# A change to a kernel

A Trainium2 kernel in Tile for eight cores. Each change is traced through the code before it is run; then its result is given, and at the end why.

## The inputs

From the reference program:

~~~python
kernel_name = 'mk_adaln_ffn_d1_seqx_r8_fa4d2c'
_drawn_inputs = setup_float32
def setup_float32(seed: int=0):
    np.random.seed(seed)
    _w = jnp.asarray
    def _rec_inputs():
        import jax
        import jax.numpy as jnp
        _rk = jax.random.key(0)
        x = -0.000125 + 0.9999 * jax.random.normal(jax.random.fold_in(_rk, 1), (128, 32, 512), jnp.float32)
        _lenS = 32 - jax.random.randint(jax.random.fold_in(_rk, 7), (128,), 0, max(1, 32 // 4) + 1, jnp.int32)
        _lenS2 = 32 - jax.random.randint(jax.random.fold_in(_rk, 8), (128,), 0, max(1, 32 // 4) + 1, jnp.int32)
        cond_128 = 0.0061147 + 1.02565 * jax.random.normal(jax.random.fold_in(_rk, 11), (128, 128), jnp.float32)
        fside_S_0 = -0.022604 + 0.987366 * jax.random.normal(jax.random.fold_in(_rk, 12), (32,), jnp.float32)
        return (x, cond_128, fside_S_0)
    x, cond_128, fside_S_0 = _rec_inputs()
    def _L0_cond_setup():
        import jax, jax.numpy as jnp
        import numpy as np
        from jax import lax
        N, C_IN, L = (32, 32, 512)
        C_OUT, K, GROUPS = (32, 9, 4)
        C_DIM, PAD, STRIDE = (128, 4, 1)
        key = jax.random.key(0)
        k1, k2, k3, k4, k5 = jax.random.split(key, 5)
        x = jax.random.normal(k1, (N, C_IN, L), dtype=jnp.float32)
        c = jax.random.normal(k2, (N, C_DIM), dtype=jnp.float32)
        weight = jax.random.normal(k3, (C_OUT, C_IN // GROUPS, K), dtype=jnp.float32)
        c_weight = jax.random.normal(k4, (C_OUT, C_DIM), dtype=jnp.float32)
        bias = jax.random.normal(k5, (C_OUT,), dtype=jnp.float32)
        return {'x': x, 'c': c, 'weight': weight, 'c_weight': c_weight, 'bias': bias}
    _L0_cond_all = _L0_cond_setup()
    _L0_cond_in = {k: v for k, v in _L0_cond_all.items() if k in ('weight', 'c_weight')}
    del _L0_cond_all
    def _L0_ffn_setup():
        import jax, jax.numpy as jnp
        import numpy as np
        D = 512
        F = 1376
        B, S = (4, 256)
        key = jax.random.key(0)
        k_x, k_g, k_u, k_d = jax.random.split(key, 4)
        scale = 0.02
        return {'x': jax.random.normal(k_x, (B, S, D), dtype=jnp.float32), 'W_gate': jax.random.normal(k_g, (F, D), dtype=jnp.float32) * scale, 'W_up': jax.random.normal(k_u, (F, D), dtype=jnp.float32) * scale, 'W_down': jax.random.normal(k_d, (D, F), dtype=jnp.float32) * scale}
    _L0_ffn_all = _L0_ffn_setup()
    _L0_ffn_in = {k: v for k, v in _L0_ffn_all.items() if k in ('W_gate', 'W_up', 'W_down')}
    del _L0_ffn_all
    return {'x': x, 'cond_128': cond_128, 'fside_S_0': fside_S_0, 'L0_cond_weight': _L0_cond_in['weight'], 'L0_cond_c_weight': _L0_cond_in['c_weight'], 'L0_ffn_W_gate': _L0_ffn_in['W_gate'], 'L0_ffn_W_up': _L0_ffn_in['W_up'], 'L0_ffn_W_down': _L0_ffn_in['W_down']}
def setup_float32(seed=0):
    import zlib
    import numpy as np
    out = dict(_drawn_inputs(seed))
    spreads = {}
    factors = {}
    for name, (base, spread) in spreads.items():
        noise = np.random.default_rng([zlib.crc32(name.encode()), seed]).standard_normal(out[name].shape)
        drawn = base * np.exp(spread * noise) if base else spread * noise
        out[name] = jnp.asarray(drawn.astype(out[name].dtype))
    for name, factor in factors.items():
        out[name] = (out[name] * factor).astype(out[name].dtype)
    return out
def setup_inputs():
    return {k: jnp.asarray(v).astype(jnp.bfloat16) for k, v in setup_float32(0).items()}
~~~

## The kernel

This version passes the check below.

~~~python
from concourse import mybir
import concourse.bass as bass
from concourse.libnrt import PhysicalAddress, get_dma_mask_from_physical, logical_to_physical_core_id
BF = mybir.dt.bfloat16
F32 = mybir.dt.float32
ALU = mybir.AluOpType
ACTF = mybir.ActivationFunctionType
ENG = mybir.EngineType
NT = 11
TA = 384
def input_shard_spec():
    ax = ("core_a", "core_b", "hbm")
    return {"x": (ax, None, None), "cond_128": (ax, None), "L0_ffn_W_down": (ax, None)}
def kernel(tc, ins, outs):
    nc = tc.nc
    x, cond, bias = ins["x"], ins["cond_128"], ins["fside_S_0"]
    cw, ctxw = ins["L0_cond_weight"], ins["L0_cond_c_weight"]
    wg, wu, wd = ins["L0_ffn_W_gate"], ins["L0_ffn_W_up"], ins["L0_ffn_W_down"]
    ov = outs[0][:, :, :].rearrange("(r t n) c l -> t (n c) r l", r=8, t=4)
    with (
        tc.sbuf_pool(name="sb", bufs=1) as sb,
        tc.sbuf_pool(name="wk", bufs=3) as wk,
        tc.psum_pool(name="ps", bufs=2) as ps,
    ):
        mask = sb.tile([32, 4], BF, name="mask")
        ident = sb.tile([128, 128], BF, name="ident")
        cwn = sb.tile([32, 8, 9], BF, name="cwn")
        ctxn = sb.tile([128, 128], BF, name="ctxn")
        brow = sb.tile([128, 32], BF, name="brow")
        e1 = sb.tile([32, 9, 4, 8], BF, name="e1")
        e2 = sb.tile([32, 15, 32], BF, name="e2")
        wp4 = sb.tile([128, 3, 4, 32], BF, name="wp4")
        ones = sb.tile([128, 128], BF, name="ones")
        sgd = sb.tile([1, 128], BF, name="sgd")
        tps = sb.tile([128, 128], BF, name="tps")
        ctxb = sb.tile([128, 32], BF, name="ctxb")
        sv = sb.tile([128, TA], F32, name="sv")
        ht = sb.tile([128, 4, 512], BF, name="ht")
        zero = sb.tile([128, 512], BF, name="zero")
        xr = [sb.tile([128, 4, 520], BF, name=f"xr{c}") for c in range(3)]
        xq = sb.tile([128, 4, 4, 512], BF, name="xq")
        cwp = sb.tile([32, 8, 16], BF, name="cwp")
        e3 = sb.tile([32, 3, 4, 4, 8], BF, name="e3")
        wq = sb.tile([128, 4, 32], BF, name="wq")
        natg = sb.tile([128, 512], BF, name="natg")
        natu = sb.tile([128, 4, 128], BF, name="natu")
        own = {m: sb.tile([128, 512], BF, name=f"own{m}") for m in "gu"}
        allw = {m: sb.tile([128, 8, 512], BF, name=f"all{m}") for m in "gu"}
        late = {(m, t): sb.tile([128, 4, 128], BF, name=f"late{m}{t}") for t in (8, 9, 10) for m in "gu"}
        latet = {(m, t): sb.tile([128, 4, 4, 32], BF, name=f"latet{m}{t}") for t in (8, 9) for m in "gu"}
        l10 = sb.tile([128, 4, 2, 4, 32], BF, name="l10")
        sg10 = sb.tile([128, 4, 4, 24], BF, name="sg10")
        a10 = sb.tile([128, 4, 4, 32], BF, name="a10")
        wdn = sb.tile([128, 2, 352], BF, name="wdn")
        wdm = sb.tile([128, 704], BF, name="wdm")
        wdt = sb.tile([128, 8, 704], BF, name="wdt")
        xn = sb.tile([128, 4, 512], BF, name="xn")
        sg = [sb.tile([128, TA], BF, name=f"sg{t}") for t in range(NT)]
        acta = [sb.tile([128, TA], BF, name=f"acta{t}") for t in range(NT)]
        actb = sb.tile([128, NT, 512 - TA], BF, name="actb")
        pieces = [(0, 0, 512), (1, 0, 512), (2, 0, 512), (3, 0, 256), (3, 256, 256)]
        np_ = len(pieces)
        ys = [sb.tile([128, w], BF, name=f"ys{k}") for k, (_, _, w) in enumerate(pieces)]
        lands = [sb.tile([128, 8, w], BF, name=f"land{k}") for k, (_, _, w) in enumerate(pieces)]
        shared = [l[:] for l in lands] + [allw["g"][:], allw["u"][:], wdt[:]]
        with tc.collective(replica_groups=[list(range(8))], shared_outs=shared, sems=np_ + 5) as cc:
            with tc.manual_schedule():
                def pads(c):
                    nc.vector.memset(xr[c][:, :, 0:4], 0.0)
                    nc.vector.memset(xr[c][:, :, 512:520], 0.0)
                pads(0)
                nc.vector.memset(mask[:], 1.0)
                nc.vector.memset(ident[:], 1.0)
                nc.vector.memset(zero[:], 0.0)
                nc.vector.memset(ctxn[:], 0.0)
                nc.vector.memset(brow[:], 0.0)
                nc.vector.memset(ones[:], 0.0)
                nc.vector.memset(ones[0:1, :], 1.0)
                nc.vector.memset(e2[:, 0:3], 0.0)
                nc.vector.memset(e2[:, 12:15], 0.0)
                for c in (1, 2):
                    pads(c)
                nc.vector.memset(cwp[:], 0.0)
                nc.vector.memset(xq[0:32, :, :, 0:1], 0.0)
                nc.vector.memset(xq[64:96, :, :, 508:509], 0.0)
                for base, cm, st in ((0, 1, -8), (7, -1, 8)):
                    nc.gpsimd.affine_select(
                        out=mask[:], in_=mask[:], compare_op=ALU.is_ge, fill=0.0,
                        base=base, pattern=[[st, 4]], channel_multiplier=cm,
                    )
                def load_x(c):
                    xc = x[4 * c : 4 * c + 4]
                    for j in range(2):
                        nc.sync.dma_start(
                            out=xr[c][32 * j : 32 * j + 32, :, 4 - j : 516 - j], in_=xc.rearrange("n c l -> c n l")
                        )
                def shift(c, lo=0, hi=4):
                    nc.vector.tensor_copy(xr[c][64:128, lo:hi, 0:518], xr[c][0:64, lo:hi, 2:520])
                rows = {m: w[:, :].rearrange("(a f) d -> a f d", a=4) for m, w in (("g", wg), ("u", wu))}
                quad = {m: w[:, :].rearrange("(a f) d -> f a d", a=4) for m, w in (("g", wg), ("u", wu))}
                nc.sync.dma_start(out=cwn[:], in_=cw[:, :, :])
                pid = nc.scalar.partition_id()
                load_x(0)
                nc.gpsimd.dma_start(out=ctxn[0:32], in_=ctxw[:, :])
                nc.gpsimd.dma_start(out=ctxn[32:48], in_=cond[:, :])
                nc.gpsimd.dma_start(out=brow[0:1], in_=bias[:].rearrange("(o c) -> o c", o=1))
                nc.gpsimd.memset(wdn[:, :, 344:352], 0.0)
                nc.gpsimd.affine_select(
                    out=ident[:], in_=ident[:], compare_op=ALU.is_equal, fill=0.0,
                    base=0, pattern=[[-1, 128]], channel_multiplier=1,
                )
                nc.scalar.dma_start(out=natg[:], in_=rows["g"][:, bass.ds(pid * 32, 32), :])
                load_x(1)
                load_x(2)
                pid2 = nc.sync.partition_id()
                for q in range(4):
                    nc.sync.dma_start(
                        out=natu[32 * q : 32 * q + 32],
                        in_=quad["u"][bass.ds(pid2 * 32, 32), :, 128 * q : 128 * q + 128],
                    )
                nc.scalar.activation(sgd[:], ones[0:1, :], ACTF.Silu)
                warm = ps.tile([128, 512], F32, name="warm", tag="pg")
                for _ in range(6):
                    nc.tensor.matmul(warm[:], zero[:, 0:128], zero[:], start=True, stop=True)
                nc.vector.tensor_tensor(
                    e1[:],
                    cwn[:].rearrange("c i k -> c k i").unsqueeze(2).broadcast_to([32, 9, 4, 8]),
                    mask[:].unsqueeze(1).unsqueeze(3).broadcast_to([32, 9, 4, 8]),
                    ALU.mult,
                )
                nc.vector.transpose(
                    e2[:, 3:12].rearrange("p k c -> p (k c)"), e1[:].rearrange("p k g i -> p (k g i)")
                )
                for j in range(4):
                    nc.vector.tensor_copy(
                        wp4[32 * j : 32 * j + 32].rearrange("p b s c -> p (b s) c"), e2[:, j : j + 12, :]
                    )
                def conv(c, tag="h", ns=range(4), hp=None):
                    if hp is None:
                        hp = ps.tile([128, 4, 128], F32, name="hp", tag=tag)
                    for n in ns:
                        for p in range(3):
                            nc.tensor.matmul(
                                hp[:, :, 32 * n : 32 * n + 32],
                                xr[c][:, n, 4 * p : 4 * p + 509 : 4],
                                wp4[:, p].rearrange("p s c -> p (s c)"),
                                start=(p == 0 and (c > 0 or n == 0)),
                                stop=(p == 2 and c > 0),
                            )
                    return hp
                def evac(c, hp):
                    nc.vector.tensor_tensor(
                        ht[:, :, 128 * c : 128 * c + 128],
                        hp[:],
                        sv[:, 128 * c - 128 : 128 * c].unsqueeze(1).broadcast_to([128, 4, 128]),
                        ALU.add,
                    )
                def petrans(src, tag, bs=range(4)):
                    pt = ps.tile([128, 128 * len(bs)], BF, name="pt", tag=tag)
                    for e, b in enumerate(bs):
                        nc.tensor.transpose(pt[:, 128 * e : 128 * e + 128], src[:, b:512:4], ident[:])
                    return pt
                for o in (0, 256):
                    ptg = petrans(natg, "pu", (o // 128, o // 128 + 1))
                    nc.scalar.copy(own["g"][:, o : o + 256], ptg[:])
                def load_natu(q):
                    nc.scalar.dma_start(
                        out=natu[32 * q : 32 * q + 32],
                        in_=quad["u"][bass.ds(pid * 32, 32), :, 128 * q : 128 * q + 128],
                    )
                shift(0, 0, 2)
                shift(0, 2, 4)
                shift(1)
                shift(2)
                hp0 = conv(0, ns=[0])
                tp = ps.tile([128, 128], BF, name="tp", tag="y")
                nc.tensor.transpose(tp[:], ctxn[:], ident[:])
                nc.scalar.copy(tps[:], tp[:])
                conv(0, hp=hp0, ns=(1, 2, 3))
                pat = "R p f -> S p R f"
                for k, o in enumerate((0, 256)):
                    cc.remote_dma_broadcast_einops(
                        allw["g"][:, :, o : o + 256], own["g"][:, o : o + 256], remote_sem=cc.sems[np_ + k], repeat=pat
                    )
                for m in "gu":
                    nc.gpsimd.memset(late[m, 10][:], 0.0)
                nc.gpsimd.memset(a10[:], 0.0)
                for db in range(2):
                    nc.gpsimd.dma_start(
                        out=wdn[:, db, 0:344],
                        in_=wd[32 * db : 32 * db + 32, :].rearrange("j (a f) -> a j f", a=4),
                    )
                sc = ps.tile([128, 32], F32, name="sc", tag="y")
                nc.tensor.matmul(sc[:], tps[:], tps[:, 0:32], start=True, stop=False)
                nc.tensor.matmul(sc[:], ones[:], brow[:], start=False, stop=True)
                nc.scalar.copy(ctxb[:], sc[:])
                hp1 = conv(1, ns=(0, 1, 2))
                def spread(out, n, rhs, start, stop):
                    nc.tensor.matmul(
                        out, ident[:, 32 + n : 33 + n].broadcast_to([128, 128]), rhs, start=start, stop=stop
                    )
                def spread_sv(lo, hi):
                    sp = ps.tile([128, hi - lo, 32], F32, name="sp", tag="y")
                    for n in range(lo, hi):
                        spread(sp[:, n - lo, :], n, ctxb[:], True, True)
                    nc.scalar.copy(sv[:, 32 * lo - 128 : 32 * hi - 128], sp[:].rearrange("p n c -> p (n c)"))
                spread_sv(4, 12)
                for n in range(4):
                    spread(
                        hp0[:, :, 32 * n : 32 * n + 32],
                        n,
                        ctxb[:].unsqueeze(1).broadcast_to([128, 4, 32]),
                        False,
                        n == 3,
                    )
                nc.scalar.copy(ht[:, :, 0:128], hp0[:])
                conv(1, hp=hp1, ns=[3])
                evac(1, hp1)
                hp2 = conv(2, "pu")
                evac(2, hp2)
                nc.scalar.copy(wq[96:128], ctxb[32:64].unsqueeze(1).broadcast_to([32, 4, 32]))
                def trans(out, src, bs=slice(0, 4)):
                    nc.vector.transpose(out, src.rearrange("p a (i b) -> p b a i", b=4)[:, bs])
                for k, o in enumerate((0, 256)):
                    trans(
                        own["u"][:, o : o + 256].rearrange("p (b a i) -> p b a i", b=2, a=4),
                        natu[:],
                        slice(2 * k, 2 * k + 2),
                    )
                    cc.remote_dma_broadcast_einops(
                        allw["u"][:, :, o : o + 256], own["u"][:, o : o + 256], remote_sem=cc.sems[np_ + 2 + k], repeat=pat
                    )
                nc.vector.tensor_copy(cwp[:, :, 3:12], cwn[:])
                for s_ in range(4):
                    nc.vector.tensor_copy(
                        e3[:, :, s_], cwp[:, :, s_ : s_ + 12].rearrange("c i (q r) -> c q r i", q=3)
                    )
                for q in range(3):
                    nc.vector.transpose(
                        wq[32 * q : 32 * q + 32].rearrange("p s c -> p (s c)"),
                        e3[:, q].rearrange("c s r i -> c (s r i)"),
                    )
                for t in (10, 8, 9):
                    nj = 32 if t < 10 else 24
                    for m in "gu":
                        for q in range(4):
                            nc.sync.dma_start(
                                out=late[m, t][32 * q : 32 * q + nj],
                                in_=quad[m][32 * t : 32 * t + nj, :, 128 * q : 128 * q + 128],
                            )
                nc.sync.dma_start(out=xn[:], in_=x[:, :, :].rearrange("(t n) c l -> (n c) t l", t=4))
                for q, lo, u, n in ((0, 0, 4, 508), (1, 0, 0, 509), (2, 4, 0, 505)):
                    for r in range(4):
                        nc.sync.dma_start(
                            out=xq[32 * q + 8 * r : 32 * q + 8 * r + 8, :, :, u : u + n],
                            in_=x[12:16, :, lo + r : lo + r + n].rearrange("n (g i) u -> i n g u", g=4),
                        )
                def late_trans(m, t):
                    trans(latet[m, t][:] if t < 10 else l10[:, :, "gu".index(m)], late[m, t][:])
                def wd_trans():
                    nc.vector.transpose(
                        wdm[:].rearrange("p (t b j) -> p t b j", b=2, j=32),
                        wdn[:].rearrange("p b (t i) -> p t b i", i=32),
                    )
                    cc.remote_dma_broadcast_einops(wdt[:], wdm[:], remote_sem=cc.sems[np_ + 4], repeat=pat)
                    cc.wait_inc(cc.sems[np_ + 4], 16, acquire=[wdt[:]])
                    nc.gpsimd.tensor_copy(
                        xq[96:128, :, :, 0:509:4],
                        ident[96:128, 108:112].unsqueeze(2).unsqueeze(3).broadcast_to([32, 4, 4, 128]),
                    )
                for m in "gu":
                    for k in range(2):
                        cc.wait_inc(
                            cc.sems[np_ + 2 * "gu".index(m) + k],
                            16,
                            acquire=[allw[m][:, :, 256 * k : 256 * k + 256]],
                        )
                def lhs(m, t, b):
                    if t < 8:
                        return allw[m][:, t, 128 * b : 128 * b + 128]
                    return latet[m, t][:, b].rearrange("p a i -> p (a i)")
                def proj(m, t, out, lo, hi, bs=range(4), first=True):
                    for b in bs:
                        nc.tensor.matmul(out, lhs(m, t, b), ht[:, 3 - b, lo:hi], start=(b == 0 and first), stop=(b == 3))
                def silu_a(t, pt):
                    nc.scalar.activation(sg[t][:], pt[:], ACTF.Silu)
                def gate_a(t, tag="pg"):
                    pt = ps.tile([128, TA], F32, name="pg", tag=tag)
                    proj("g", t, pt[:], 0, TA)
                    silu_a(t, pt)
                def up_a(t, tag="pu"):
                    pt = ps.tile([128, TA], F32, name="pu", tag=tag)
                    proj("u", t, pt[:], 0, TA)
                    nc.vector.tensor_tensor(acta[t][:], sg[t][:], pt[:], ALU.mult)
                two = ("pg", "h")
                pts = [ps.tile([128, TA], F32, name="pg", tag=two[t % 2]) for t in range(4)]
                for lo, hi in ((0, 128), (128, 256), (256, TA)):
                    for t in range(4):
                        proj("g", t, pts[t][:, lo:hi], lo, hi, (0, 1), lo == 0)
                for t in range(4):
                    proj("g", t, pts[t][:], 0, TA, (2, 3))
                    silu_a(t, pts[t])
                for t in range(4, 8):
                    gate_a(t, two[t % 2])
                    if t == 5:
                        late_trans("g", 10)
                        wd_trans()
                after = {
                    k: lambda m=m, t=t: late_trans(m, t)
                    for k, m, t in ((2, "u", 10), (4, "g", 8), (6, "u", 8))
                }
                pus = [ps.tile([128, TA], F32, name="pu", tag=("pu", "y")[t % 2]) for t in range(4)]
                for t in range(4):
                    proj("u", t, pus[t][:], 0, TA, (0, 1))
                for t in range(8):
                    if t < 4:
                        proj("u", t, pus[t][:], 0, TA, (2, 3))
                        nc.vector.tensor_tensor(acta[t][:], sg[t][:], pus[t][:], ALU.mult)
                    else:
                        up_a(t, ("pu", "h")[t % 2])
                    if t in after:
                        after[t]()
                def tile10(lo, hi, tag):
                    pt = ps.tile([128, hi - lo, 2, 4, 24], F32, name="pt10", tag=tag)
                    for i in range(lo, hi):
                        for b in range(4):
                            nc.tensor.matmul(
                                pt[:, i - lo],
                                ht[:, 3 - b, 128 * i : 128 * i + 128],
                                l10[:, b, :, :, 0:24],
                                start=(b == 0),
                                stop=(b == 3),
                            )
                    nc.scalar.activation(sg10[:, lo:hi], pt[:, :, 0], ACTF.Silu)
                    nc.vector.tensor_tensor(a10[:, lo:hi, :, 0:24], sg10[:, lo:hi], pt[:, :, 1], ALU.mult)
                def trans10(lo, hi, out, tag):
                    pt = ps.tile([128, hi - lo, 128], BF, name="ptt10", tag=tag)
                    for i in range(lo, hi):
                        nc.tensor.transpose(pt[:, i - lo], a10[:, i].rearrange("p a i -> p (a i)"), ident[:])
                    nc.scalar.copy(out, pt[:].rearrange("p t k -> p (t k)"))
                tile10(0, 2, "pg")
                tile10(2, 3, "pg")
                late_trans("g", 9)
                late_trans("u", 9)
                gate_a(8, "h")
                up_a(8)
                trans10(0, 3, acta[10][:], "y")
                gate_a(9, "h")
                up_a(9)
                def down(k, step=256):
                    i, o, w = pieces[k]
                    for d in range(o, o + w, step):
                        dn = min(step, o + w - d)
                        py = ps.tile([128, dn], F32, name="py", tag="y")
                        for t in range(NT):
                            nc.tensor.matmul(
                                py[:],
                                acta[t][:, 128 * i : 128 * i + 128] if i < 3 else actb[:, t, :],
                                wdt[:, d // 64 : (d + dn) // 64, 64 * t : 64 * t + 64],
                                start=(t == 0),
                                stop=(t == NT - 1),
                            )
                        nc.vector.tensor_tensor(ys[k][:, d - o : d - o + dn], py[:], xn[:, i, d : d + dn], ALU.add)
                for k in range(3):
                    down(k)
                    if k == 1:
                        hp3 = ps.tile([128, 4, 128], F32, name="hp3", tag="h")
                        for n in range(4):
                            for g in range(4):
                                o = 32 * n + 8 * g
                                nc.tensor.matmul(
                                    hp3[:, :, o : o + 8],
                                    xq[:, n, g, 0:509:4],
                                    wq[:, :, 8 * g : 8 * g + 8],
                                    start=True,
                                    stop=True,
                                )
                        nc.scalar.copy(ht[:, :, TA:512], hp3[:])
                tile10(3, 4, "h")
                for ts in (range(0, 4), range(4, 8), range(8, 10)):
                    n = len(ts)
                    pb = {}
                    for m in "gu":
                        pt = ps.tile([128, 4, 128], F32, name=f"p{m}", tag=f"p{m}")
                        for e, t in enumerate(ts):
                            proj(m, t, pt[:, e, :], TA, 512)
                        pb[m] = pt
                    sb_ = wk.tile([128, 4, 128], BF, name="sgb")
                    nc.scalar.activation(sb_[:, 0:n], pb["g"][:, 0:n], ACTF.Silu)
                    nc.vector.tensor_tensor(actb[:, ts[0] : ts[0] + n], sb_[:, 0:n], pb["u"][:, 0:n], ALU.mult)
                    if ts[0] == 0:
                        trans10(3, 4, actb[:, 10, :], "h")
                for k in range(3, np_):
                    down(k, 192 if k == np_ - 1 else 256)
            for arm in tc.SwitchCoreId([ENG.Pool, ENG.SP], n=128):
                rank = arm.logical % 8
                base = arm.logical - rank
                if rank == 0:
                    cc.wait_entry_barrier(synchronizes=[lands[0][:]])
                    def store_own(k):
                        i, o, w = pieces[k]
                        nc.sync.dma_start(out=ov[i][:, 0, o : o + w], in_=ys[k][:])
                    for k, (i, o, w) in enumerate(pieces):
                        if k < np_ - 1:
                            store_own(k)
                        if k == np_ - 2:
                            store_own(np_ - 1)
                        tot = sum(
                            bin(
                                get_dma_mask_from_physical(
                                    logical_to_physical_core_id(base + r, arm.node_id_4, trn_type="TRN2"),
                                    logical_to_physical_core_id(base, arm.node_id_4, trn_type="TRN2"),
                                )
                            ).count("1")
                            for r in range(1, 8)
                        )
                        cc.wait_inc(cc.sems[k], tot, acquire=[lands[k][:]])
                        nc.sync.dma_start(
                            out=ov[i][:, 1:8, o : o + w], in_=lands[k][:, 1:8, :]
                        )
                else:
                    pd = logical_to_physical_core_id(base, arm.node_id_4, trn_type="TRN2")
                    pa = PhysicalAddress.from_phys(pd, node_id=arm.node_id_4)
                    mask = get_dma_mask_from_physical(arm.pa.phys, pd)
                    for k in range(np_):
                        cc.remote_dma(
                            lands[k][:, rank, :],
                            ys[k][:],
                            remote_sem=cc.sems[k],
                            pid=pa.pnc,
                            routing_id=pa.rid,
                            dma_engine_mask=mask,
                        )
~~~

## The check

Each version is built for the chip and then run in the instruction-level simulator with its race detector on. The run must end, and the outputs must be finite and agree with the reference within bounds. A version can fail by a data race, a semaphore race, a deadlock, NaN or inf, wrong values, a read of memory that it has not written, or a refusal by the build. The simulator fills memory that was never written with NaN and refuses most reads of bytes that still belong to an earlier tile. Tile gives a tile its slot at its first write; tiles of one tag take their slots in the order in which the code first writes them, while other ready work may be reordered; a deadlock over slots is found when the kernel is built.

## Change 1, to the kernel above

~~~diff
--- before.py
+++ after.py
@@ -51,12 +51,14 @@
         l10 = sb.tile([128, 4, 2, 4, 32], BF, name="l10")
         sg10 = sb.tile([128, 4, 4, 24], BF, name="sg10")
         a10 = sb.tile([128, 4, 4, 32], BF, name="a10")
+        b10 = sb.tile([128, 4, 3, 32], BF, name="b10")
+        c10 = sb.tile([128, 4, 3, 32], BF, name="c10")
         wdn = sb.tile([128, 2, 352], BF, name="wdn")
         wdm = sb.tile([128, 704], BF, name="wdm")
         wdt = sb.tile([128, 8, 704], BF, name="wdt")
         xn = sb.tile([128, 4, 512], BF, name="xn")
         sg = [sb.tile([128, TA], BF, name=f"sg{t}") for t in range(NT)]
-        acta = [sb.tile([128, TA], BF, name=f"acta{t}") for t in range(NT)]
+        acta = [sb.tile([128, TA], BF, name=f"acta{t}") for t in range(NT - 1)]
         actb = sb.tile([128, NT, 512 - TA], BF, name="actb")
         pieces = [(0, 0, 512), (1, 0, 512), (2, 0, 512), (3, 0, 256), (3, 256, 256)]
         np_ = len(pieces)
@@ -248,13 +250,10 @@
                                 out=late[m, t][32 * q : 32 * q + nj],
                                 in_=quad[m][32 * t : 32 * t + nj, :, 128 * q : 128 * q + 128],
                             )
-                nc.sync.dma_start(out=xn[:], in_=x[:, :, :].rearrange("(t n) c l -> (n c) t l", t=4))
-                for q, lo, u, n in ((0, 0, 4, 508), (1, 0, 0, 509), (2, 4, 0, 505)):
-                    for r in range(4):
-                        nc.sync.dma_start(
-                            out=xq[32 * q + 8 * r : 32 * q + 8 * r + 8, :, :, u : u + n],
-                            in_=x[12:16, :, lo + r : lo + r + n].rearrange("n (g i) u -> i n g u", g=4),
-                        )
+                for h in (0, 2):
+                    nc.sync.dma_start(
+                        out=xn[:, h : h + 2], in_=x[4 * h : 4 * h + 8].rearrange("(t n) c l -> (n c) t l", t=2)
+                    )
                 def late_trans(m, t):
                     trans(latet[m, t][:] if t < 10 else l10[:, :, "gu".index(m)], late[m, t][:])
                 def wd_trans():
@@ -340,11 +339,22 @@
                     nc.scalar.copy(out, pt[:].rearrange("p t k -> p (t k)"))
                 tile10(0, 2, "pg")
                 tile10(2, 3, "pg")
+                nc.vector.transpose(b10[:].rearrange("p a t i -> p (a t) i"), a10[:, 0:3].rearrange("p t a i -> p a t i"))
+                for q in range(4):
+                    nc.sync.dma_start(
+                        out=c10[:, q].rearrange("(a i) t j -> a i (t j)", a=4),
+                        in_=b10[32 * q : 32 * q + 32].rearrange("i a t j -> a i (t j)"),
+                    )
+                for q, lo, u, n in ((0, 0, 4, 508), (1, 0, 0, 509), (2, 4, 0, 505)):
+                    for r in range(4):
+                        nc.sync.dma_start(
+                            out=xq[32 * q + 8 * r : 32 * q + 8 * r + 8, :, :, u : u + n],
+                            in_=x[12:16, :, lo + r : lo + r + n].rearrange("n (g i) u -> i n g u", g=4),
+                        )
                 late_trans("g", 9)
                 late_trans("u", 9)
                 gate_a(8, "h")
                 up_a(8)
-                trans10(0, 3, acta[10][:], "y")
                 gate_a(9, "h")
                 up_a(9)
                 def down(k, step=256):
@@ -355,7 +365,7 @@
                         for t in range(NT):
                             nc.tensor.matmul(
                                 py[:],
-                                acta[t][:, 128 * i : 128 * i + 128] if i < 3 else actb[:, t, :],
+                                actb[:, t, :] if i == 3 else c10[:, :, i, :] if t == 10 else acta[t][:, 128 * i : 128 * i + 128],
                                 wdt[:, d // 64 : (d + dn) // 64, 64 * t : 64 * t + 64],
                                 start=(t == 0),
                                 stop=(t == NT - 1),
~~~

### Trace

1. The diff, hunk by hunk.
- Tiles: adds `b10` and `c10`, each [128,4,3,32] bf16 (768 B a partition); `acta` falls from 11 tiles to 10. Net growth is 768 B a partition, so a space sum is not needed.
- Loads: `xn` comes in two DMAs (h=0, 2); the twelve `xq` DMAs leave this place.
- After `tile10(2, 3, "pg")`: one Vector transpose `a10` -> `b10`, four sync DMAs `b10` -> `c10`, then the twelve `xq` DMAs. `trans10(0, 3, acta[10][:], "y")` goes.
- `down`: the stationary operand for t=10, i<3 becomes `c10[:, :, i, :]`.

2. Does the split `xn` load keep its rows? For h=0 it takes `x[0:8]` with t=2, so n=4: `xn[:,0]` holds batches 0..3 and `xn[:,1]` holds 4..7. For h=2 it takes `x[8:16]`, giving `xn[:,2]` 8..11 and `xn[:,3]` 12..15. The old "(t n)" with t=4 gave the same rows. Both write all 128 partitions before `down(0)` reads `xn[:, 0, ...]`. It closes on the indices.

3. Can `xq` be read before it is loaded? Its reader is `xq[:, n, g, 0:509:4]` in the block after `down(1)`, later in the code than the moved loads, and Tile supplies the semaphores. Partitions 0:96 come from these DMAs and the edge memsets; 96:128 come from `nc.gpsimd.tensor_copy(xq[96:128, ...])` in `wd_trans`. The edges hold too: q=0 writes columns 4..511, and reads at offset 0, step 4, touch column 0, which `memset(xq[0:32, :, :, 0:1])` wrote. q=2 writes 0..504, and column 508 is memset. Only time moves.

4. Can the new queue order deadlock? On sync, the `c10` DMAs wait for the Vector transpose, which waits for `tile10(2,3)`. That needs `ht` and `l10`, and through `l10` the `late[m,10]` loads, which are issued earlier on sync. The `xq` DMAs behind them are needed only by hp3. No earlier work waits on a later DMA. The removed `trans10` only takes one allocation from tag "y"; the next user of "y" is `py`, whose slots are released by its own `tensor_tensor` reads. There is no cycle.

5. Is the transpose's data right? For quadrant q and block (a,t), each 32x32 block is transposed, so `b10[32q+i, a, t, j] = a10[32q+j, t, a, i]`. The input is `a10[:, 0:3]` viewed p a t i, sizes [128,4,3,32]; the output view is "p (a t) i", sizes [128,12,32]. Element order agrees, with 1152/3 = 384 elements a partition on both sides. The ranks differ, 3 against 4; whether the transpose builder demands equal shapes is not shown, and the Trainium skill does not say. All inputs are written: columns 0:24 by `tile10`, and 24:32 by `nc.gpsimd.memset(a10[:], 0.0)`. `tile10(3, 4, "h")` later writes only `a10[:, 3]`, outside the slice read.

6. Is the intended result of the DMAs right? Wanted: `c10[32a+i, q, t, j]` holds token 32q+j, row (a,i). As logical arrays, out is [4,32,96] over (a, i, (t j)) and in is [4,32,96] over (a, i, (t j)), so `c10[32a+i,q,t,j] = b10[32q+i,a,t,j] = a10[32q+j,t,a,i]`. For q=0, a=0, i=0: partition 0 receives feature row 0 of tokens 0..31. For q=3, a=3, i=23: partition 119 receives tokens 96..127. This equals the removed PE transpose. The index algebra closes; legality of the patterns remains.

7. What are the patterns as a DMA takes them? One row of `b10` or `c10` is 384 elements.
- Destination: `c10[:, q].rearrange("(a i) t j -> a i (t j)", a=4)`, giving [[32*384, 4], [384, 32], [1, 96]]. Dim 1 steps one whole partition.
- Source: `b10[32*q : 32*q+32].rearrange("i a t j -> a i (t j)")`, giving [[96, 4], [384, 32], [1, 96]]. Dim 0 is a step of 96 elements within a row, and the partition is dim 1.

Is that operand legal? The Trainium skill on DMA engines states that an SBUF-side DMA pattern whose non-leading dim steps whole partitions mis-addresses: the partition comes from dim 0 only, and later steps run inside that partition's row. It adds that neuron-cc rejects the plain transposed form, while other forms build and mis-address. The source has its partition moved behind a free dim, which is a transposed form.

8. What follows if it were accepted with that addressing? On the destination, i=31 steps 31*384*2 = 23,808 B past the row start in partitions 0, 32, 64, 96, where `c10` is only 768 B long; the other 124 partitions of `c10` stay unwritten. `down(0)` at t=10 then reads `c10[:, :, 0, :]` over all 128 partitions. By that rule the bytes are not there. If the simulator instead indexes flat partition*row+element, step 6 holds and the data is right. The printed lines do not show which model the check uses.

9. Do other DMAs in the kernel have this form? `xr[c][32 * j : ...]`, `late[m, t][32 * q : ...]`, `wdn[:, db, 0:344]` and `xq[...]` all keep the partition as dim 0 and rearrange the DRAM side. No existing SBUF-side operand supports the new form, so the suspicion stays open.

10. Is the new stationary operand acceptable? `c10[:, :, i, :]` is [128,4,32], 128 columns with block step 96, partitions in dim 0. Column order is (q, j), token 32q+j, matching `py` rows and `xn[:, i]`. Steps are within the free dims, so the partition rule is kept. For i=3, `actb[:, t, :]` is chosen first, and `actb[:, 10, :]` comes from `trans10(3, 4, ...)`. For t<10, `acta[t]` exists. `acta[10]` is never indexed, because the conditional takes `c10` first.

11. Weighing. Loads, waits, PSUM tags, values and padding all close. The one serious fault is the pair of SBUF-side patterns in the four `c10` DMAs, with the partition outside dim 0 or split over two dims. The stated rule makes them illegal in effect: the transposed source is the form the compiler rejects, and if built, the data lands elsewhere and `down(0)` reads unwritten `c10`. A refusal would be met first, at the build. The doubt is that a flat-indexing simulator would make the result correct. The forecast is a refusal by the build, with a pass a real alternative.

Verdict before the run: the build refuses it (chance of passing: 42 in 100).

### Result

The version was refused by the build.

~~~text
AssertionError: matmul: the stationary operand (lhsT) lowers to [[384, 128], [96, 4], [1, 32]], which must be a [K, M] pattern with exactly one free dimension (got 3 dims including the partition dim); slice or rearrange lhsT so its free dims merge (the compiler back end: "RHS AP can only have one free dimension")
~~~

## Trying a fix

The message refuses the stationary operand of `down` for `t == 10`. The change declares `c10` as [128, 4, 3, 32], so one partition holds 384 elements, and `c10[:, :, i, :]` lowers to [384, 128], [96, 4], [1, 32]. The four 32-element runs lie 96 apart, with the other two values of `i` between them, so they cannot merge into one free dimension. The `c10` line in `down` set it off; step 10 had accepted it. A repair can put the 128 columns of one `i` side by side. Laying `c10` out as [128, 3, 128] does so without another copy. The DMAs that fill it must then change too. They get the partition in dim 0 on both sides, one DMA for each `q` and `a`, which also removes the addressing hazard of step 7.

~~~diff
--- before.py
+++ after.py
@@ -53,5 +53,5 @@
         a10 = sb.tile([128, 4, 4, 32], BF, name="a10")
         b10 = sb.tile([128, 4, 3, 32], BF, name="b10")
-        c10 = sb.tile([128, 4, 3, 32], BF, name="c10")
+        c10 = sb.tile([128, 3, 128], BF, name="c10")
         wdn = sb.tile([128, 2, 352], BF, name="wdn")
         wdm = sb.tile([128, 704], BF, name="wdm")
@@ -342,8 +342,9 @@
                 nc.vector.transpose(b10[:].rearrange("p a t i -> p (a t) i"), a10[:, 0:3].rearrange("p t a i -> p a t i"))
                 for q in range(4):
-                    nc.sync.dma_start(
-                        out=c10[:, q].rearrange("(a i) t j -> a i (t j)", a=4),
-                        in_=b10[32 * q : 32 * q + 32].rearrange("i a t j -> a i (t j)"),
-                    )
+                    for a in range(4):
+                        nc.sync.dma_start(
+                            out=c10[32 * a : 32 * a + 32, :, 32 * q : 32 * q + 32],
+                            in_=b10[32 * q : 32 * q + 32, a],
+                        )
                 for q, lo, u, n in ((0, 0, 4, 508), (1, 0, 0, 509), (2, 4, 0, 505)):
                     for r in range(4):
@@ -366,5 +367,5 @@
                             nc.tensor.matmul(
                                 py[:],
-                                actb[:, t, :] if i == 3 else c10[:, :, i, :] if t == 10 else acta[t][:, 128 * i : 128 * i + 128],
+                                actb[:, t, :] if i == 3 else c10[:, i, :] if t == 10 else acta[t][:, 128 * i : 128 * i + 128],
                                 wdt[:, d // 64 : (d + dn) // 64, 64 * t : 64 * t + 64],
                                 start=(t == 0),
~~~

`c10[:, i, :]` lowers to 128 partitions and one run of 128 elements. The sixteen DMAs cover all 4 by 4 blocks of 32 partitions and 32 columns, each [32, 3, 32] on both sides, so `c10[32a+i, t, 32q+j]` receives `b10[32q+i, a, t, j]`. The tile keeps its 768 bytes a partition. The remaining risk is the Vector transpose into `b10`, whose two views differ in rank, and whatever the first refusal hid. A pass is likely. Chance of passing: 85 in 100.

The patched version passed the check.

The pass confirms that the one-run stationary operand is accepted, and that the transpose with unequal ranks gives right values under the check. The patch cures the fault for the check and keeps the transpose, the removed `trans10` and the moved loads. It gives up four `c10` DMAs for sixteen. The new layout of `c10` needs a new destination pattern in any case; whether the partition order of the old DMAs was itself a fault is not shown, since no version that contains it ran. The patched version was not run on a chip.

## Why change 1 failed

The rule comes from the message: a matmul's stationary operand (outside `perf_mode=DoubleRow`) is a [K, M] pattern with exactly one free dimension, so any free dims of its slice have to merge into one stride. The lines before the change kept it: `trans10(0, 3, acta[10][:], "y")` stored the 128 columns of each `i` side by side, and `acta[t][:, 128 * i : 128 * i + 128]` and `actb[:, t, :]` each have one contiguous free dim.

On a chip. The build refuses this version, so no program exists and nothing reaches a chip.

The trace in hindsight. The outcome was reached by a wrong cause: step 11 blamed the `c10` DMA patterns, while the message names the matmul operand.

Step 10 had the deciding facts, "128 columns with block step 96", but tested them against another rule: "Steps are within the free dims, so the partition rule is kept" is true and does not ask how many free dims a stationary operand may have.

Step 11 is false in "The one serious fault is the pair of SBUF-side patterns": the fault that stopped the build is the matmul operand, which its list of checked points leaves out.

The result leaves open how the DMAs of steps 7 and 8 would be addressed, since no version that contains them ran. The patched version replaces them with sixteen that have the partition in dim 0 on both sides. It keeps the transpose line unchanged, so its pass settles step 5's doubt for the check: views of ranks 3 and 4 are accepted and the values are right.

To carry over. When a matmul's stationary operand (outside `perf_mode=DoubleRow`) becomes a slice of a multi-dimensional tile, multiply out the steps of its free dims and check that they merge into one stride.
